# A change to a kernel

A Trainium2 kernel in Tile for eight cores. Each change is traced through the code before it is run; then its result is given, and at the end why.

## The inputs

From the reference program:

~~~python
kernel_name = 'mk_hybrid_d1_jaxref_r4_d2869d'
~~~

The reference program's inputs, by name, type and shape, before any split over the cores:

~~~text
L0_attn_a_x: bfloat16 [2, 1024, 512]
L0_attn_a_w_in: bfloat16 [2560, 512]
L0_attn_a_w_out: bfloat16 [512, 512]
L0_attn_b_Wq1: bfloat16 [512, 512]
L0_attn_b_Wq2: bfloat16 [512, 512]
L0_attn_b_Wk: bfloat16 [512, 512]
L0_attn_b_Wv: bfloat16 [512, 512]
L0_attn_b_Wlam: bfloat16 [512, 16]
L0_attn_b_Wo: bfloat16 [512, 512]
L0_ffn_w_gate_up: bfloat16 [4096, 512]
L0_ffn_w_proj: bfloat16 [512, 2048]
~~~

## The kernel

This version passes the check below. Parts that the changes do not touch are left out, as marked.

~~~python
import numpy as np
from concourse import mybir
import concourse.bass as bass
AF = mybir.ActivationFunctionType
ALU = mybir.AluOpType
AX = mybir.AxisListType
BF = mybir.dt.bfloat16
F32 = mybir.dt.float32
F16 = mybir.dt.float16
I32 = mybir.dt.int32
GROUPS = [list(range(8))]
RMS_EPS = 1.1920928955078125e-07
LN_EPS = 1e-5
NEG = -1.0e30
SCALE = 1.0 / float(np.sqrt(32.0))
def input_shard_spec():
    return {
        "L0_attn_a_x": ("core_a", ("core_b", "hbm"), None),
        "L0_attn_a_w_out": (("core_a", "core_b", "hbm"), None),
        "L0_ffn_w_gate_up": (("core_a", "core_b", "hbm"), None),
        "L0_ffn_w_proj": (None, ("core_a", "core_b", "hbm")),
    }
def bc(ap, shape):
    return ap.to_broadcast(shape)
class K:
    pass
def one(op):
    op()
    yield
def zipped(*gens):
    gens = list(gens)
    while gens:
        for g in list(gens):
            if next(g, 1) is not None:
                gens.remove(g)
RSQ = 64.0 / 9.0
def rsqrt(k, x, y, t, w):
    vec = k.nc.vector
# ... lines 39 to 58 left out
def layernorm(k, pool, src, xn, name):
    vec = k.nc.vector
    st = pool.tile([128, 6], F32, name=name + "_st")
    mv = pool.tile([128, 2], F32, name=name + "_mv")
    s = pool.tile([128, 4], F32, name=name + "_s")
# ... lines 64 to 72 left out
def transpose_tokens(k, psp, xn, dst, copy, name):
    nc = k.nc
    tp = psp.tile([128, 4, 128], F16, name=name + "_tp", tag="tp")
    for c in range(4):
        nc.tensor.transpose(tp[:, c, :], xn[:, c * 128:(c + 1) * 128], k.identh[:])
    copy(dst, tp[:])
class Quant:
    def __init__(self, k, pool, w, ng, name):
        self.k, self.w, self.ng = k, w, ng
        self.s = pool.tile([128, ng], F32, name=name + "_s")
        self.sc = pool.tile([128, ng], BF, name=name + "_sc")
        self.thr = pool.tile([128, ng], F32, name=name + "_thr")
        self.A = pool.tile([128, ng, 64], BF, name=name + "_A")
        self.T = pool.tile([128, ng, 64], BF, name=name + "_T")
        self.S = pool.tile([128, ng, 64], BF, name=name + "_S")
    def scales(self):
        self.k.nc.vector.tensor_reduce(self.s[:], self.w, axis=AX.X, op=ALU.add, apply_absolute_value=True)
        yield
        yield from self.thresholds()
    def scales_pool(self, sb):
        pool = self.k.nc.gpsimd
        t = sb.tile([128, self.ng, 32], F32, name="halved")
        pool.tensor_add(t[:], self.A[:, :, 0:32], self.A[:, :, 32:64])
        pool.tensor_add(t[:, :, 0:16], t[:, :, 0:16], t[:, :, 16:32])
        yield
        for n in (8, 4, 2):
            pool.tensor_add(t[:, :, 0:n], t[:, :, 0:n], t[:, :, n:2 * n])
        pool.tensor_add(self.s[:].unsqueeze(2), t[:, :, 0:1], t[:, :, 1:2])
        yield
    def scales_scalar(self):
        for g in range(self.ng):
            self.k.nc.scalar.activation(self.A[:, g, :], self.w[:, g, :], AF.Abs, accum_out=self.s[:, g:g + 1])
    def thresholds(self):
        vec = self.k.nc.vector
        vec.tensor_scalar(self.sc[:], self.s[:], 1.0 / 64.0, 1e-8, ALU.mult, ALU.max)
        yield
        vec.tensor_single_scalar(self.thr[:], self.sc[:], 0.501953125, ALU.mult)
        yield
        vec.tensor_single_scalar(self.thr[:].bitcast(I32), self.thr[:].bitcast(I32), -65536, ALU.bitwise_and)
        yield
    def spread(self):
        pool = self.k.nc.gpsimd
        pool.tensor_copy(self.T[:], bc(self.thr[:].unsqueeze(2), [128, self.ng, 64]))
        pool.tensor_copy(self.S[:], bc(self.sc[:].unsqueeze(2), [128, self.ng, 64]))
    def words(self, ap):
        return ap.rearrange("p g f -> p (g f)").bitcast(I32)
    def magnitude(self):
        self.k.nc.vector.tensor_single_scalar(self.words(self.A[:]), self.words(self.w), 0x7FFF7FFF, ALU.bitwise_and)
    def compare(self, eng):
        eng.tensor_tensor(self.T[:], self.A[:], self.T[:], ALU.is_gt)
    def scale(self, eng):
        eng.tensor_mul(self.T[:], self.T[:], self.S[:])
    def sign(self):
        self.k.nc.vector.scalar_tensor_tensor(self.words(self.T[:]), self.words(self.w), -2147450880, self.words(self.T[:]), ALU.bitwise_and, ALU.bitwise_or)
def warm(k, psp, n):
    ps = psp.tile([128, 512], F32, name="warm_ps", tag="mm")
    for _ in range(n):
        k.nc.tensor.matmul(ps[:], k.ident[:], bc(k.zeros[:].unsqueeze(1), [128, 4, 128]), start=True, stop=True)
class FFN:
    def __init__(self, k, pool):
        self.k, self.pool, self.pend = k, pool, []
        self.xt = [pool.tile([128, 4, 128], F16, name=f"f_xt{t}") for t in range(2)]
        self.h = [[pool.tile([128, 2, 128], BF, name=f"f_h{i}_{t}") for t in range(2)] for i in range(8)]
        self.hs = [[pool.tile([128, 2, 128], BF, name=f"f_hs{i}_{t}") for t in range(2)] for i in range(8)]
        self.ms = pool.tile([128, 2, 4], F32, name="f_ms")
        self.tiles = [(i, 4 * (i % 4) + 2 * (i // 4) + hb, hb) for i in range(8) for hb in range(2)]
    def transpose(self, psp, xn, t, copy):
        transpose_tokens(self.k, psp, xn, self.xt[t][:], copy, f"f{t}")
    def square(self, keep=0):
        while len(self.pend) > keep:
            i, t = self.pend.pop(0)
            self.k.nc.scalar.activation(self.hs[i][t][:], self.h[i][t][:], AF.Square)
    def hidden(self, psp, i, t):
        self.activate(i, t, self.multiply(psp, i, t))
    def multiply(self, psp, i, t):
        k, nc = self.k, self.k.nc
        j, R = i // 4, i % 4
        ps = psp.tile([128, 4, 128], F32, name="f_gu", tag="mm")
        for gu in range(2):
            for hb in range(2):
                for c in range(4):
                    nc.tensor.matmul(ps[:, 2 * gu + hb, :], k.wg[j][:, R + 4 * gu, c, hb * 128:(hb + 1) * 128], self.xt[t][:, c, :], start=(c == 0), stop=(c == 3))
        return ps
    def activate(self, i, t, ps):
        nc = self.k.nc
        th = self.pool.tile([128, 2, 128], BF, name="f_th", bufs=3)
        sg = self.pool.tile([128, 2, 128], BF, name="f_sg", bufs=3)
        nc.scalar.activation(th[:], ps[:, 0:2], AF.Tanh, scale=0.5)
        self.square(1)
        nc.vector.scalar_tensor_tensor(sg[:], th[:], 1.0, ps[:, 0:2], ALU.add, ALU.mult)
        nc.vector.tensor_mul(self.h[i][t][:], sg[:], ps[:, 2:4])
        self.pend.append((i, t))
    def project(self, psp, t, finish, split=False, mid=None, sums=3):
        for n, _ in enumerate(self.project_steps(psp, t, finish, split, sums)):
            if n == 3 and mid:
                mid()
    def project_steps(self, psp, t, finish, split=False, sums=3, cuts=(4, 8, 12)):
        k, nc, ms = self.k, self.k.nc, self.ms[:, t]
        po = psp.tile([128, 512], F32, name="f_po", tag="mm")
        def part(c0, c1, n0, n1):
            for n, (i, w, hb) in list(enumerate(self.tiles))[n0:n1]:
                nc.tensor.matmul(po[:, c0:c1], self.h[i][t][:, hb, :], k.wp[:, w // 2, (w % 2) * 512 + c0:(w % 2) * 512 + c1], start=(n == 0), stop=(n == 15))
        for n in range(4):
            if n == sums:
                self.square()
                pss = psp.tile([128, 1], F32, name="f_ss", tag="tp")
                for m, (i, w, hb) in enumerate(self.tiles):
                    nc.tensor.matmul(pss[:], self.hs[i][t][:, hb, :], k.onesc[:], start=(m == 0), stop=(m == 15))
                nc.vector.tensor_scalar(ms[:, 0:1], pss[:], RSQ / 2048.0, RSQ * 4.0 * RMS_EPS, ALU.mult, ALU.add)
                zipped(rsqrt(k, ms[:, 0:1], ms[:, 1:2], ms[:, 2:3], ms[:, 3:4]))
                yield
            if n < 3:
                part(0, 256 if split else 512, cuts[n - 1] if n else 0, cuts[n])
                yield
        if split:
            part(0, 256, cuts[2], 16)
            finish(po, ms[:, 1:2], 0, 256)
            po = psp.tile([128, 512], F32, name="f_po", tag="st")
            part(256, 512, 0, 16)
            finish(po, ms[:, 1:2], 256, 512)
        else:
            part(0, 512, cuts[2], 16)
            finish(po, ms[:, 1:2], 0, 512)
SHIFT_FIRST, SHIFT = 0.0, 40.0
LIFT = (SHIFT - SHIFT_FIRST) / SCALE
def attention_units():
    def piece(kt, pq, off):
        r0 = (kt + 1 - pq) // 2
        return (kt, r0, off, (4 - r0) * 128)
    def expand(us, b, pq):
        return [(b, pq, pr, [piece(kt, pq, off) for kt, off in u]) for u in us for pr in range(2)]
    early = [[(0, 0)], [(2, 0), (6, 384)]]
    late = {0: [[(1, 0), (5, 384)], [(4, 0), (3, 256)]], 1: [[(0, 0)], [(1, 0)], [(2, 0), (6, 384)], [(3, 0), (7, 384)], [(4, 0), (5, 256)]]}
    first = [expand(us, b, 0) for us, b in ((early, 0), (early, 1), (late[0], 0), (late[0], 1))]
    second = [[u for u in expand(late[1], b, 1) if u[2] == pr] for b in range(2) for pr in range(2)]
    return sum(first, []), sum(second, [])
class Attention:
    def __init__(self, k, sp, psp, q_r, k_r, km, v_r, y_s, bufs):
        self.k, self.sp, self.psp, self.q, self.kk, self.km, self.v, self.y, self.bufs = k, sp, psp, q_r, k_r, km, v_r, y_s, bufs
        first, second = attention_units()
        self.units = first + second
        self.half = len(first)
        self.narrow = 16
        self.plain = 8
        self.st, self.P, self.acc, self.part = {}, {}, {}, {}
        self.rall = sp.tile([128, 2, 2, 2, 4, 2], F32, name="rall")
        self.bad = sp.tile([128, 2, 32], BF, name="bad")
        self.flag = sp.tile([1, 2], I32, name="flag")
        self.todo = [u for b in range(2) for pr in range(2) for u in range(self.half) if self.units[u][0] == b and self.units[u][2] == pr]
        self.todo += range(self.half, len(self.units))
        self.left, self.spent = {}, bufs[:4]
        for u in self.todo:
            g = self.units[u][:3]
            self.left[g] = self.left.get(g, 0) + 1
    def scores(self, u):
        if u >= len(self.units):
            return
        nc, k = self.k.nc, self.k
        b, pq, pr, pieces = self.units[u]
        first = pq == 0 and pieces[0][0] == 0
        marks = [off for kt, r0, off, n in pieces if kt % 2 == pq and (first or u >= self.plain)]
        s = self.st[u] = self.psp.tile([128, 2, 512], F32, name="st", tag="st", bufs=3)
        for x, (kt, r0, off, n) in enumerate(pieces):
            for i in range(2):
                h, kr, kc = 2 * pr + i, 4 * b + kt // 2, slice((kt % 2) * 128, (kt % 2) * 128 + 128)
                if u < self.narrow:
                    rows, where = slice(32 * h, 32 * h + 32), dict(tile_position=(32 * h, 0))
                    keys = self.kk[rows, kr, kc]
                else:
                    rows, where = slice(0, 128), {}
                    keys = self.km[:, h, kr, kc]
                nc.tensor.matmul(s[:, i, off:off + n].rearrange("p (r f) -> p r f", f=128), keys, self.q[rows, 4 * b + r0:4 * b + 4, pq * 128:pq * 128 + 128], start=(x == 0), stop=(x == len(pieces) - 1 and not marks), **where)
        for x, off in enumerate(marks):
            for i in range(2):
                nc.tensor.matmul(s[:, i, off:off + 128], k.ident[:], k.lift[:, 0 if first else 1], start=False, stop=(x == len(marks) - 1))
    def probs(self, u):
        nc, k = self.k.nc, self.k
        b, pq, pr, pieces = self.units[u]
        s, n = self.st.pop(u), sum(x[3] for x in pieces)
        p = self.P[u] = self.bufs.pop(0)
        nc.scalar.activation(p[:, :, 0:n], s[:, :, 0:n], AF.Exp, scale=SCALE, bias=k.nshift[:])
        if u < self.plain and pieces[0][0]:
            for kt, r0, off, m in pieces:
                d = p[:, :, off:off + 128]
                nc.gpsimd.affine_select(out=d, in_=d, pattern=[[0, 2], [1, 128]], compare_op=ALU.is_ge, fill=0.0, base=0, channel_multiplier=-1)
    def values(self, last, count):
        nc = self.k.nc
        while self.todo and self.todo[0] <= last and count:
            u = self.todo.pop(0)
            count -= 1
            b, pq, pr, pieces = self.units[u]
            g = (b, pq, pr)
            start = g not in self.acc
            if start:
                self.acc[g] = self.psp.tile([128, 4, 2, 33], F32, name="acc", tag="mm" if pr and (b or not pq) else "acc", bufs=1)
            a, p = self.acc[g], self.P.pop(u)
            self.left[g] -= 1
            for x, (kt, r0, off, n) in enumerate(pieces):
                c = (2 * (kt % 2) + pr) * 33
                for R in range(r0, 4):
                    for i in range(2):
                        o = off + (R - r0) * 128
                        nc.tensor.matmul(a[:, R, i, :], p[:, i, o:o + 128], self.v[:, 4 * b + kt // 2, c:c + 33], start=(start and x == 0 and R == r0 and i == 0), stop=(not self.left[g] and x == len(pieces) - 1 and R == 3 and i == 1))
            if not any(p is w for w in self.spent):
                self.bufs.append(p)
            if not self.left[g]:
                self.combine(b, pq, pr)
                if pq or pr:
                    return
    def combine(self, b, pq, pr):
        vec, sp, a = self.k.nc.vector, self.sp, self.acc[b, pq, pr]
        ra = self.rall[:, pq, b, pr]
        vec.reciprocal(ra, a[:, :, :, 32])
        y = sp.tile([128, 4, 2, 32], F32, name=f"yp{pr}", tag=f"yp{pr}", bufs=2)
        if pr == 0:
            vec.tensor_mul(y[:], a[:, :, :, 0:32], bc(ra.unsqueeze(3), [128, 4, 2, 32]))
            self.part[b, pq] = y
            return
        r = sp.tile([128, 4, 2], F32, name="r", tag="r", bufs=2)
        vec.tensor_mul(r[:], ra, self.v[:, 4 * b:4 * b + 4, 132 + 2 * pq:134 + 2 * pq])
        vec.tensor_mul(y[:], a[:, :, :, 0:32], bc(r[:].unsqueeze(3), [128, 4, 2, 32]))
        vec.tensor_sub(self.y[pq][:, 4 * b:4 * b + 4, :], self.part[b, pq][:].rearrange("p r i f -> p r (i f)"), y[:].rearrange("p r i f -> p r (i f)"))
    def done(self, pq):
        return not any(self.units[u][1] == pq for u in self.todo)
    def check(self, pq):
        vec = self.k.nc.vector
        rv = self.rall[:, pq].rearrange("p b q r i -> p (b q r i)")
        vec.tensor_single_scalar(self.bad[:, 0], rv, 1e32, ALU.is_gt)
        vec.scalar_tensor_tensor(self.bad[:, 1], rv, 1e-35, self.bad[:, 0], ALU.is_lt, ALU.add)
    def count(self, pq, pf):
        k = self.k
        k.nc.tensor.matmul(pf, k.onesc[:], self.bad[:, 1], start=True, stop=True)
        k.nc.vector.tensor_reduce(self.flag[:, pq:pq + 1], pf, axis=AX.X, op=ALU.max)
def attention_true_max(k, tc, sp, big, wq, wk, score_tiles, pt, acc, q_r, k_r, v_r, y, pq):
    nc = k.nc
    qb, kb = wk[:, 0:1024].bitcast(F16), wk[:, 1024:2048].bitcast(F16)
    ss, mask = wq[:, 0:2048].bitcast(F32), wk[:, 2048:3072]
    vb = sp.tile([128, 4, 132], BF, name="vb")
    lb = sp.tile([128, 4, 2], BF, name="lb")
    yb = sp.tile([128, 4, 64], BF, name="yb")
    wide, p, ps = big[:, 0:1920], big[:, 2048:3072], big[:, 3072:4096]
    nc.gpsimd.memset(wide, 0.0)
    nc.gpsimd.affine_select(out=wide, in_=wide, pattern=[[-1, 1920]], compare_op=ALU.is_ge, fill=NEG, base=896, channel_multiplier=1)
    with tc.For_i(0, 2, name="batch") as b:
        nc.vector.tensor_copy(qb.rearrange("p (r f) -> p r f", r=4), q_r[:, bass.ds(b * 4, 4), :])
        nc.vector.tensor_copy(kb.rearrange("p (r f) -> p r f", r=4), k_r[:, bass.ds(b * 4, 4), :])
        nc.vector.tensor_copy(vb[:], v_r[:, bass.ds(b * 4, 4), 0:132])
        nc.vector.tensor_copy(lb[:], v_r[:, bass.ds(b * 4, 4), 132 + 2 * pq:134 + 2 * pq])
        with tc.For_i(0, 4, name="tile") as t:
            qt = sp.tile([128, 128], F16, name="qt")
            nc.vector.tensor_copy(qt[:], qb[:, bass.ds(t * 256 + pq * 128, 128)])
            nc.vector.tensor_copy(mask, wide[:, bass.ds(896 - pq * 128 - t * 256, 1024)])
            nm = sp.tile([128, 1], F32, name="nm")
            for j in range(4):
                for hf in range(2):
                    cols = slice(hf * 512, hf * 512 + 512)
                    nc.tensor.matmul(score_tiles[hf], qt[32 * j:32 * j + 32, :], kb[32 * j:32 * j + 32, cols], start=True, stop=True, tile_position=(32 * j, 0))
                    nc.vector.tensor_add(ss[:, cols], score_tiles[hf], mask[:, cols])
                nc.vector.tensor_reduce(nm[:], ss, axis=AX.X, op=ALU.max, negate=True)
                nc.vector.tensor_single_scalar(nm[:], nm[:], SCALE, ALU.mult)
                nc.scalar.activation(p, ss, AF.Exp, scale=SCALE, bias=nm[:])
                for kt in range(8):
                    nc.tensor.transpose(pt[:, kt * 128:kt * 128 + 128], p[:, kt * 128:kt * 128 + 128], k.ident[:])
                nc.scalar.copy(ps, pt)
                for kt in range(8):
                    c = (2 * (kt % 2) + j // 2) * 33
                    nc.tensor.matmul(acc[:, j, :], ps[:, kt * 128:kt * 128 + 128], vb[:, kt // 2, c:c + 33], start=(kt == 0), stop=(kt == 7))
            r = sp.tile([128, 4], F32, name="r")
            nc.vector.reciprocal(r[:], acc[:, :, 32])
            nc.vector.tensor_mul(r[:, 2:4].unsqueeze(1), r[:, 2:4].unsqueeze(1), lb[:, bass.ds(t, 1), :])
            yn = sp.tile([128, 4, 32], F32, name="yn")
            nc.vector.tensor_mul(yn[:], acc[:, :, 0:32], bc(r[:].unsqueeze(2), [128, 4, 32]))
            yt = sp.tile([128, 64], BF, name="yt")
            nc.vector.tensor_sub(yt[:], yn[:, 0:2].rearrange("p a f -> p (a f)"), yn[:, 2:4].rearrange("p a f -> p (a f)"))
            nc.vector.tensor_copy(yb[:, bass.ds(t, 1), :], yt[:].unsqueeze(1))
        nc.vector.tensor_copy(y[:, bass.ds(b * 4, 4), :], yb[:])
def kernel(tc, ins, outs):
    nc = tc.nc
    k = K()
    k.nc = nc
    x = ins["L0_attn_a_x"]
    out = outs[0]
    pid = nc.partition_id()
    vec, act, pool, pe = nc.vector, nc.scalar, nc.gpsimd, nc.tensor
    with tc.sbuf_pool(name="const", bufs=1) as cp:
        ident = cp.tile([128, 128], BF, name="ident")
        identh = cp.tile([128, 128], F16, name="identh")
        ones = cp.tile([128, 128], BF, name="ones")
        zeros = cp.tile([128, 128], BF, name="zeros")
        half = cp.tile([128, 1], F32, name="half")
        nshift = cp.tile([128, 1], F32, name="nshift")
        lift = cp.tile([128, 2, 128], BF, name="lift")
        k.onesc = cp.tile([128, 1], BF, name="onesc")
        selw = cp.tile([128, 28], BF, name="selw")
        selT = cp.tile([16, 512], BF, name="selT")
        k.ident, k.identh, k.zeros, k.nshift, k.lift = ident, identh, zeros, nshift, lift
        k.wg = [cp.tile([128, 8, 4, 256], BF, name=f"wg{j}") for j in range(2)]
        k.wp = cp.tile([128, 8, 1024], BF, name="wp")
        x2 = [cp.tile([128, 512], F32, name=f"x2_{t}") for t in range(2)]
        x3 = [cp.tile([128, 512], F32, name=f"x3_{t}") for t in range(2)]
        wpr = cp.tile([128, 4, 256], BF, name="wpr")
        Qp = Quant(k, cp, wpr[:].rearrange("p c (g f) -> p (c g) f", f=64), 16, "qp")
        wqn = cp.tile([128, 2, 4, 512], BF, name="wqn")
        wkn = cp.tile([128, 4, 512], BF, name="wkn")
        pT = cp.tile([128, 2, 512], BF, name="pT")
        xt0 = [cp.tile([128, 512], BF, name=f"xt0_{t}") for t in range(2)]
        fp = cp
        if True:
            sched = tc.manual_schedule()
            sched.__enter__()
            s1 = tc.sbuf_pool(name="s1", bufs=1)
            sp = s1.__enter__()
            p1 = tc.psum_pool(name="ps1", bufs=1)
            psp = p1.__enter__()
            class PS:
                @staticmethod
                def tile(shape, dt, name, tag):
                    tag = {"f_po": "tp", "f_ss": "mm"}.get(name, tag)
                    return psp.tile(shape, dt, name=name, tag=tag, bufs=2 if tag == "tp" else 6)
            wir = {y: sp.tile([64, 512], BF, name=f"wir{y}") for y in (3,)}
            wirr = sp.tile([64, 5, 512], BF, name="wirr")
            wor = sp.tile([64, 512], BF, name="wor")
            wgr = cp.tile([128, 4, 512], BF, name="wgr")
            order = (3, 1, 2, 0, 4, 5)
            winS = {y: sp.tile([128, 4, 64], BF, name=f"winS{y}") for y in order}
            winG = {y: sp.tile([128, 8, 4, 64], BF, name=f"winG{y}") for y in order}
            def fl(t):
                return t[:].rearrange("p c f -> p (c f)")
            wiv = ins["L0_attn_a_w_in"].rearrange("(y q) d -> q y d", y=5)
            nc.sync.dma_start(out=wir[3][:], in_=wiv[bass.ds(pid * 64, 64), 3])
            for t in range(2):
                nc.sync.dma_start(out=xt0[t][:], in_=x.rearrange("b (t p) d -> t p (b d)", p=128)[t])
            nc.sync.dma_start(out=wirr[:, 0:3], in_=wiv[bass.ds(pid * 64, 64), 0:3])
            nc.sync.dma_start(out=wirr[:, 4], in_=wiv[bass.ds(pid * 64, 64), 4])
            nc.sync.dma_start(out=wgr[:], in_=ins["L0_ffn_w_gate_up"].rearrange("(c p) d -> p c d", p=128))
            nc.sync.dma_start(out=wor[:], in_=ins["L0_attn_a_w_out"][:, :])
            pool.memset(k.onesc[:], 1.0)
            first = sp.tile([128, 1], F32, name="first")
            act.activation(first[:], k.onesc[:], AF.Exp)
            pool.memset(ones[:], 1.0)
            pool.affine_select(out=ident[:], in_=ones[:], pattern=[[-1, 128]], compare_op=ALU.is_equal, fill=0.0, base=0, channel_multiplier=1)
            pool.tensor_copy(identh[:], ident[:])
            pool.memset(half[:], 0.5)
            pool.memset(nshift[:], -SHIFT)
            pool.memset(zeros[:], 0.0)
            d1 = [sp.tile([128, 8, 64], F32, name=f"d1_{i}") for i in range(2)]
            pool.affine_select(out=selw[:], in_=ones[:, 0:28], pattern=[[-32, 28]], compare_op=ALU.is_ge, fill=0.0, base=12 * 32, channel_multiplier=1)
            pool.affine_select(out=selw[:], in_=selw[:], pattern=[[32, 28]], compare_op=ALU.is_ge, fill=0.0, base=31 - 12 * 32, channel_multiplier=-1)
            pool.memset(selT[:], 1.0)
            pool.affine_select(out=selT[:], in_=selT[:], pattern=[[1, 512]], compare_op=ALU.is_ge, fill=0.0, base=0, channel_multiplier=-32)
            pool.affine_select(out=selT[:], in_=selT[:], pattern=[[-1, 512]], compare_op=ALU.is_ge, fill=0.0, base=31, channel_multiplier=32)
            cw = tc.collective(replica_groups=GROUPS, shared_outs=[winG[y][:] for y in order], sems=6, stream="w")
            cc_ = cw.__enter__()
            def send(y):
                n_ = order.index(y)
                src = wor[:] if y == 5 else wir[3][:] if y == 3 else wirr[:, y, :]
                tp = PS.tile([128, 4, 64], BF, name="wtp", tag="tp")
                for kk in range(4):
                    pe.transpose(tp[:, kk, :], src[:, kk * 128:(kk + 1) * 128], ident[0:64, 0:64])
                act.copy(winS[y][:], tp[:])
                inc = cc_.remote_dma_broadcast_einops(winG[y][:].rearrange("p r c f -> p r (c f)"), winS[y][:].rearrange("p c f -> p (c f)"), remote_sem=cc_.sems[n_], repeat="R p f -> S p R f")
                cc_.wait_inc(cc_.sems[n_], inc, acquire=[winG[y][:]])
            warm(k, PS, 4)
            send(3)
            warm(k, PS, 3)
            send(1)
            send(2)
            warm(k, PS, 7)
            xn = [sp.tile([128, 512], F16, name=f"l0_xn{t}") for t in range(2)]
            xnT = sp.tile([128, 4, 256], F16, name="l0_xt")
# ... lines 443 to 447 left out
            def proj(y):
                ph = []
                for hf in range(2):
                    ps = PS.tile([128, 2, 256], F32, name=f"pj{y}", tag="mm")
                    ph.append(ps)
                    for c in range(2):
                        for kk in range(4):
                            for h in range(2):
                                pe.matmul(ps[64 * h:64 * h + 64, c, :], winG[y][:, 2 * (2 * hf + c) + h, kk, :], xnT[:, kk, :], start=(kk == 0), stop=(kk == 3), tile_position=(0, 64 * h))
                return ph
# ... lines 458 to 462 left out
            def fill0():
                Qg[0].magnitude()
                yield
                Qg[0].compare(vec)
                yield
            zipped(fill0())
            def halves(shape, dt, name):
                return [sp.tile(shape, dt, name=f"{name}{i}") for i in range(2)]
# ... lines 471 to 473 left out
            L = halves([128, 8, 64], F32, "L")
# ... lines 475 to 483 left out
            for y in (0, 4, 5):
                send(y)
            cw.__exit__(None, None, None)
            halving = Qg[1].scales_pool(sp)
            next(halving)
# ... lines 489 to 499 left out
            cs = sp.tile([128, 32], F32, name="cs")
# ... lines 501 to 507 left out
            pm = PS.tile([128, 2, 16], F32, name="pm", tag="tp")
# ... lines 509 to 511 left out
            mq = sp.tile([128, 32], F32, name="mq")
            rq = halves([128, 32], F32, "rq")
            rw = sp.tile([128, 32], F32, name="rw")
            rqb = sp.tile([128, 32], BF, name="rqb")
            def state(i):
                eng = (vec, pool)[i]
                eng.tensor_mul(kt[i][:], kt[i][:], v[i][:])
                yield
                eng.tensor_mul(wgt[i][:], kt[i][:], wgt[i][:])
                yield
                vec.tensor_tensor_scan(fl(L[i]), fl(a[i]), wgt[i][:], 0.0, ALU.mult, ALU.add)
                yield
                vec.tensor_copy(cs[:, 8 * i:8 * i + 8], pre[i][:, :, 63])
                vec.tensor_copy(cs[:, 16 + 8 * i:24 + 8 * i], L[i][:, :, 63])
                yield
            def rms():
                vec.tensor_scalar(mq[:], pm[:].rearrange("p t h -> p (t h)"), 1.0 / 32.0, RMS_EPS, ALU.mult, ALU.add)
                yield
                yield from rsqrt(k, mq[:], rq[0][:], rq[1][:], rw[:])
                vec.tensor_copy(rqb[:], rq[0][:])
                yield
            zipped(state(0))
            zipped(state(1))
            ev = sp.tile([128, 8, 32], F32, name="ev")
# ... lines 536 to 539 left out
            cc_.wait_inc(cc_.sems[0], inc, acquire=[ev[:]])
            ce.__exit__(None, None, None)
            g1 = halves([128, 512], BF, "g1")
            gn = halves([128, 512], BF, "gn")
# ... lines 544 to 551 left out
            dP = sp.tile([128, 4, 33], F32, name="dP")
            dL = sp.tile([128, 4, 33], F32, name="dL")
            E = sp.tile([128, 4, 33], F32, name="E")
            evv = ev[:].rearrange("p r (z c h) -> p z c r h", z=2, c=4)
            cin = sp.tile([128, 4, 4], F32, name="cin")
# ... lines 557 to 580 left out
            gT = [cp.tile([128, 4, 256], BF, name=f"gT{j}") for j in range(2)]
            def gather(j, between=None):
                qv = Qg[j].T[:].rearrange("p (c g) f -> p c (g f)", c=2)
                tp = PS.tile([128, 4, 256], BF, name="gtp", tag="tp")
                for cc in range(2):
                    for kk in range(4):
                        pe.transpose(tp[:, kk, cc * 128:(cc + 1) * 128], qv[:, cc, kk * 128:(kk + 1) * 128], ident[:])
                if between:
                    between()
                act.copy(gT[j][:], tp[:])
                inc = cc_.remote_dma_broadcast_einops(k.wg[j][:].rearrange("p r c f -> p r (c f)"), gT[j][:].rearrange("p c f -> p (c f)"), remote_sem=cc_.sems[j], repeat="R p f -> S p R f")
                cc_.wait_inc(cc_.sems[j], inc, acquire=[k.wg[j][:]])
            M = halves([128, 8, 64], F32, "M")
            qm = halves([128, 512], BF, "qm")
            y1 = halves([128, 2, 256], BF, "y1")
            for i in (1, 0):
                (pool if i else vec).tensor_mul(M[i][:], pre[i][:], bc(cin[:, 2 * i:2 * i + 2].rearrange("p c h -> p (c h)").unsqueeze(2), [128, 8, 64]))
            for i, n in enumerate(("L0_attn_b_Wq1", "L0_attn_b_Wq2")):
                act.dma_start(out=wqn[:, i], in_=ins[n].rearrange("(c p) d -> p c d", p=128))
            rqT = sp.tile([16, 256], BF, name="rqT")
            prt = PS.tile([16, 256], BF, name="prt", tag="tp")
            pb = [PS.tile([128, 2, 256], F32, name=f"pb{i}", tag="mm") for i in range(2)]
            def spread_rms():
                warm(k, PS, 3)
                for tt in range(2):
                    pe.transpose(prt[:, tt * 128:(tt + 1) * 128], rqb[:, tt * 16:(tt + 1) * 16], ident[:])
                act.copy(rqT[:], prt[:])
# ... lines 608 to 612 left out
            po = [PS.tile([128, 512], F32, name=f"po1_{t}", tag="mm") for t in range(2)]
            def outproj(y, start, stop, tts=(0, 1), cs=range(4)):
                for tt in tts:
                    for c in cs:
                        pe.matmul(po[tt][:], y(c, tt), winG[5][:, :, c, :], start=(start and c == 0), stop=(stop and c == 3))
            outproj(lambda c, tt: gv[c // 2][:, c % 2, tt * 128:(tt + 1) * 128], True, False)
            for i in range(2):
# ... lines 620 to 626 left out
            def pre1(tt):
                if tt == 1:
                    Qg[1].sign()
                vec.tensor_add(x2[tt][:], po[tt][:], xt0[tt][:])
                return x2[tt]
            Qp.scales_scalar()
            f_xn = [fp.tile([128, 512], F16, name=f"f_xn{t}") for t in range(2)]
            zipped(layernorm(k, fp, pre1(0)[:], f_xn[0][:], "f_ln0"), Qp.thresholds())
            Qp.spread()
            zipped(layernorm(k, fp, pre1(1)[:], f_xn[1][:], "f_ln1"), one(lambda: Qp.compare(vec)))
            s1.__exit__(None, None, None)
            att = tc.sbuf_pool(name="att", bufs=1, reuse_waits="tile")
            ap = att.__enter__()
            wq = ap.tile([128, 4, 8, 128], BF, name="wq")
            wk = ap.tile([128, 4, 8, 4, 32], BF, name="wk")
            q_s = [ap.tile([128, 8, 128], F16, name=f"q_s{t}") for t in range(2)]
            k_s = [ap.tile([128, 8, 128], F16, name=f"k_s{t}") for t in range(2)]
            v_s = ap.tile([128, 8, 136], BF, name="v_s")
            q_r = ap.tile([128, 8, 256], F16, name="q_r")
            k_r = ap.tile([128, 8, 256], F16, name="k_r")
            km = ap.tile([128, 4, 8, 256], F16, name="km")
            v_r = ap.tile([128, 8, 136], BF, name="v_r")
            y_s = [ap.tile([128, 8, 64], BF, name=f"y_s{t}") for t in range(2)]
            y_r = [ap.tile([128, 8, 64], BF, name=f"y_r{t}") for t in range(2)]
            wv = ap.tile([128, 4, 512], BF, name="wv")
            wo = ap.tile([128, 4, 512], BF, name="wo")
            wl = ap.tile([128, 4, 16], BF, name="wl")
            mark = ap.tile([1, 16], BF, name="mark")
            def load_weights():
                nc.sync.dma_start(out=wv[:], in_=ins["L0_attn_b_Wv"].rearrange("(c p) d -> p c d", p=128))
                nc.sync.dma_start(out=wl[:], in_=ins["L0_attn_b_Wlam"].rearrange("(c p) d -> p c d", p=128))
                nc.sync.dma_start(out=wo[:], in_=ins["L0_attn_b_Wo"].rearrange("(c p) d -> p c d", p=128))
                pool.memset(v_s[:, :, 0:132].rearrange("p s (a f) -> p s a f", f=33)[:, :, :, 32:33], 1.0)
            def gather_b():
                gather(1)
                cf.__exit__(None, None, None)
            def quant_b():
                Qp.scale(pool)
                for i in range(2):
                    pool.tensor_copy(wk[:, :, :, i, :], wkn[:, :, (i // 2) * 256:(i // 2) * 256 + 256].rearrange("p c (s f) -> p c s f", s=8))
            def quant_c():
                Qp.sign()
            def quant_d():
                qpv = Qp.T[:].rearrange("p (c g) f -> p c (g f)", c=4)
                tp = PS.tile([128, 2, 512], BF, name="ptp", tag="tp")
# ... lines 672 to 676 left out
                cp_.wait_inc(cp_.sems[0], inc, acquire=[k.wp[:]])
                cm.__exit__(None, None, None)
                for i in range(2):
                    pool.tensor_copy(wq[:, :, :, i * 64:(i + 1) * 64], wqn[:, i].rearrange("p c (s f) -> p c s f", s=8))
# ... lines 681 to 687 left out
            def weights():
                nc.sync.dma_start(out=mark[:], in_=f1.h[0][1][0:1, 0, 0:16])
                load_weights()
            xn2 = [fp.tile([128, 512], F16, name=f"l2_xn{t}") for t in range(2)]
            xb = [fp.tile([128, 4, 128], F16, name=f"l2_xt{t}") for t in range(2)]
            def finish1(tt):
                def finish(po, r, c0, c1):
                    vec.scalar_tensor_tensor(x3[tt][:], po[:], r, x2[tt][:], ALU.mult, ALU.add)
                    zipped(layernorm(k, fp, x3[tt][:], xn2[tt][:], f"l2_{tt}"))
                return finish
# ... lines 698 to 716 left out
            tl = fp.tile([128, 2, 16], F32, name="tl")
            ca = tc.collective(replica_groups=GROUPS, shared_outs=[q_r[:], k_r[:], v_r[:]], sems=5, stream="a")
            cc_ = ca.__enter__()
            wkv = wk[:].rearrange("p c s a f -> p c s (a f)")
            s3 = tc.sbuf_pool(name="s3", bufs=1, reuse_waits="tile")
            sp = s3.__enter__()
            class PS2:
                @staticmethod
                def tile(shape, dt, name, tag="mm"):
                    return psp2.tile(shape, dt, name=name, tag=tag if tag == "acc" else "mm", bufs=1)
            class PS3:
                @staticmethod
                def tile(shape, dt, name, tag):
                    return psp2.tile([128, 4, 512], dt, name=name, tag="st", bufs=3)[:, :, 0:128]
            def two(t):
                return t[:].rearrange("p (i g) f -> p i (g f)", i=2)
            early = [wqn[:, i, 2 * j:2 * j + 2] for i in range(2) for j in range(2)] + [w[:, 2 * j:2 * j + 2] for w in (wkn, wgr) for j in range(2)]
            early += [two(t) for t in (Qp.A, Qp.S, Qg[1].A, Qg[1].S, Qp.T, Qg[1].T, gT[0], gT[1], wpr)] + [pT[:]]
            def project_qk(tt, w, s, hf, tag="mm"):
                ps = (PS2 if tt else PS).tile([128, 4, 128], F32, name="pqk", tag=tag)
                for i in range(4):
                    for c in range(4):
                        pe.matmul(ps[:, i, :], w[:, c, hf * 4 + i, :], xb[tt][:, c, :], start=(c == 0), stop=(c == 3))
                if tt == 0 and hf == 1:
                    act.copy(s[tt][:, 4:6, :], ps[:, 0:2])
                    vec.tensor_copy(s[tt][:, 6:8, :], ps[:, 2:4])
                else:
                    (act.copy if tt == 0 else vec.tensor_copy)(s[tt][:, hf * 4:hf * 4 + 4, :], ps[:])
            def exchange(n_, tt, s, d):
                inc = cc_.remote_dma_broadcast_einops(d[:, :, tt * 128:(tt + 1) * 128], s[tt][:], remote_sem=cc_.sems[2 * n_ + tt], rearrange="R p S f -> S p R f")
                cc_.wait_inc(cc_.sems[2 * n_ + tt], inc, acquire=[d[:, :, tt * 128:(tt + 1) * 128]])
            def spread_keys(tt, h, copy):
                rows, cols = slice(32 * h, 32 * h + 32), slice(tt * 128, tt * 128 + 128)
                copy(km[rows, h, :, cols], k_r[rows, :, cols])
            def project_v(tt):
                pl = PS2.tile([128, 16], F32, name="pl", tag="mm")
                for c in range(4):
                    pe.matmul(pl[:], xb[tt][:, c, :], wl[:, c, :], start=(c == 0), stop=(c == 3))
                pv = PS2.tile([128, 512], F32, name="pv2", tag="acc")
                for c in range(4):
                    pe.matmul(pv[:], xb[tt][:, c, :], wv[:, c, :], start=(c == 0), stop=(c == 3))
                yield
                act.activation(tl[:, tt, :], pl[:], AF.Tanh, scale=0.5)
                for hf in range(2):
                    vec.tensor_copy(v_sv[:, :, tt, hf, 0:32], pv[:, hf * 256:hf * 256 + 256].rearrange("p (s f) -> p s f", s=8))
                vec.tensor_scalar(v_sl[:, :, tt, :], tl[:, tt, :].rearrange("p (s h) -> p s h", s=8), 0.5, 0.5, ALU.mult, ALU.add)
            transpose_tokens(k, PS, xn2[0], xb[0][:], act.copy, "l20")
            next(project1)
            f1.square()
            for n_, (w, s, d) in enumerate(((wkv, k_s, k_r), (wq[:], q_s, q_r))):
                for hf in range(2):
                    project_qk(0, w, s, hf)
                exchange(n_, 0, s, d)
            for h in range(4):
                spread_keys(0, h, pool.tensor_copy)
            zipped(project1)
            p1.__exit__(None, None, None)
            p2 = tc.psum_pool(name="ps2", bufs=1, reuse_waits="tile")
            psp2 = p2.__enter__()
            at = Attention(k, sp, psp2, q_r, k_r, km, v_r, y_s, early)
            for u in range(3):
                at.scores(u)
            at.probs(0)
            v0 = project_v(0)
            next(v0)
            at.scores(3)
            at.probs(1)
            transpose_tokens(k, PS3, xn2[1], xb[1][:], vec.tensor_copy, "l21")
            at.probs(2)
            zipped(v0)
            at.scores(4)
            project_qk(1, wkv, k_s, 0, "mm")
            at.scores(5)
            at.probs(3)
            project_qk(1, wkv, k_s, 1, "acc")
            exchange(0, 1, k_s, k_r)
            at.scores(6)
            at.probs(4)
            at.scores(7)
            at.probs(5)
            v1 = project_v(1)
            next(v1)
            at.scores(8)
            at.probs(6)
            at.scores(9)
            at.probs(7)
            zipped(v1)
            inc = cc_.remote_dma_broadcast_einops(v_r[:], v_s[:], remote_sem=cc_.sems[4], rearrange="R p S f -> S p R f")
            cc_.wait_inc(cc_.sems[4], inc, acquire=[v_r[:]])
            project_qk(1, wq[:], q_s, 0, "mm")
            at.scores(10)
            at.probs(8)
            at.scores(11)
            at.probs(9)
            project_qk(1, wq[:], q_s, 1, "acc")
            exchange(1, 1, q_s, q_r)
            ca.__exit__(None, None, None)
            at.scores(12)
            at.probs(10)
            at.scores(13)
            for h in range(4):
                spread_keys(1, h, (vec, pool)[h // 2].tensor_copy)
            f2 = f1
            x5 = [sp.tile([128, 512], BF, name=f"x5_{t}") for t in range(2)]
            yT2 = [sp.tile([128, 4, 128], BF, name=f"yT2_{t}") for t in range(2)]
            po3 = {}
            def correct(tt, score_tiles, pt, acc):
                sched.__exit__(None, None, None)
                nbad = nc.values_load(at.flag[0:1, tt:tt + 1], min_val=0, max_val=128)
                with tc.If(nbad > 0):
                    with tc.sbuf_pool(name=f"s3b{tt}", bufs=1) as sp2:
                        attention_true_max(k, tc, sp2, wqn[:].rearrange("p a c f -> p (a c f)"), wq[:].rearrange("p c s f -> p (c s f)"), wk[:].rearrange("p c s a f -> p (c s a f)"), score_tiles(), pt(), acc(), q_r, k_r, v_r, y_s[tt], tt)
                return tc.manual_schedule()
            def send_y(tt):
                with tc.collective(replica_groups=GROUPS, shared_outs=[y_r[tt][:]], sems=1, stream="a") as cc_:
                    inc = cc_.remote_dma_broadcast_einops(y_r[tt][:], y_s[tt][:], remote_sem=cc_.sems[0], rearrange="R p S f -> S p R f")
                    cc_.wait_inc(cc_.sems[0], inc, acquire=[y_r[tt][:]])
            def turn_y(psp, tt, copy):
                yf = y_r[tt][:].rearrange("p r f -> p (r f)")
                tp = psp.tile([128, 4, 128], BF, name="ytp", tag="tp")
                for c in range(4):
                    pe.transpose(tp[:, c, :], yf[:, c * 128:(c + 1) * 128], ident[:])
                copy(yT2[tt][:], tp[:])
            def outproj_y(psp, tt):
                po = psp.tile([128, 512], F32, name="po3", tag="mm")
                for c in range(4):
                    pe.matmul(po[:], yT2[tt][:, c, :], wo[:, c, :], start=(c == 0), stop=(c == 3))
                    if c == 1:
                        yield
                vec.tensor_add(x2[tt][:], po[:], x3[tt][:])
                yield
                for n, _ in enumerate(layernorm(k, fp, x2[tt][:], f_xn[tt][:], f"f_ln{tt}")):
                    if n in (0, 3, 7):
                        yield
            N, H = len(at.units), at.half
            step = None
            for u in range(11, N):
                at.probs(u)
                if step is None and at.done(0):
                    at.check(0)
                    step = u
                late = u - step if step is not None else -1
                if late == 4:
                    free = psp2.tile([128, 2, 512], F32, name="st", tag="st", bufs=3)
                    sched = correct(0, lambda: [free[:, 0], free[:, 0]], lambda: PS2.tile([128, 1024], BF, name="fpt", tag="mm")[:], lambda: free[:, 1, 0:132].rearrange("p (j f) -> p j f", j=4))
                    sched.__enter__()
                    send_y(0)
                at.scores(u + 3)
                if late == 2:
                    at.count(0, PS2.tile([1, 32], F32, name="pf", tag="mm")[:])
                if u >= 12:
                    at.values(u - 1, 4 if step is None else 2)
                if late == 7:
                    turn_y(PS2, 0, vec.tensor_copy)
                    tail = outproj_y(PS2, 0)
                if late > 7:
                    next(tail, 0)
                if late == 14:
                    f2.transpose(PS2, f_xn[0], 0, vec.tensor_copy)
            class PS:
                @staticmethod
                def tile(shape, dt, name, tag):
                    if name in ("f_gu", "f_ss") or tag == "st":
                        t = psp2.tile([128, 2, 512], F32, name=name, tag="st", bufs=3)[:, 0]
                        return t.rearrange("p (a b) -> p a b", a=shape[1]) if len(shape) == 3 else t[:, 0:shape[1]]
                    return psp2.tile(shape, dt, name=name, tag="mm" if tag == "tp" else "acc", bufs=1)
            gu = [f2.multiply(PS, 0, 0)]
            while at.todo:
                at.values(N, N)
            at.check(1)
            gu.append(f2.multiply(PS, 1, 0))
            f2.activate(0, 0, gu[0])
            gu.append(f2.multiply(PS, 2, 0))
            at.count(1, PS2.tile([1, 32], F32, name="pf", tag="mm")[:])
            f2.activate(1, 0, gu[1])
            gu.append(f2.multiply(PS, 3, 0))
            f2.activate(2, 0, gu[2])
            free = psp2.tile([128, 2, 512], F32, name="st", tag="st", bufs=3)
            sched = correct(1, lambda: [free[:, 0], free[:, 0]], lambda: PS2.tile([128, 1024], BF, name="fpt", tag="mm")[:], lambda: free[:, 1, 0:132].rearrange("p (j f) -> p j f", j=4))
            sched.__enter__()
            send_y(1)
            f2.activate(3, 0, gu[3])
            for i in range(4, 8):
                newest = f2.multiply(PS, i, 0)
                if i == 7:
                    zipped(rest)
                f2.activate(i, 0, newest)
                if i == 4:
                    turn_y(PS, 1, act.copy)
                if i == 5:
                    rest = outproj_y(PS, 1)
                    next(rest)
                    next(rest)
                    next(rest)
                if i == 6:
                    next(rest)
            pieces = ((0, 0, 512), (1, 0, 256), (1, 256, 512))
            wk_ = wk[:].rearrange("p c s a f -> p (c s a f)")
            every = [wq[:].rearrange("p c s f -> p (c s f)").rearrange("p (r f) -> p r f", r=8)]
            every += [wk_[:, 2048 * i:2048 * i + 2048].rearrange("p (r f) -> p r f", r=8) for i in range(2)]
            ce = tc.collective(replica_groups=GROUPS, shared_outs=every, sems=3, stream="a")
            cc_ = ce.__enter__()
            ov = out.rearrange("b t d -> (b t) d").rearrange("(r t p) d -> t p r d", t=2, p=128)
            def finish2(tt):
                def finish(po, r, c0, c1):
                    n_ = pieces.index((tt, c0, c1))
                    vec.scalar_tensor_tensor(x5[tt][:, c0:c1], po[:, c0:c1], r, x2[tt][:, c0:c1], ALU.mult, ALU.add)
                    inc = cc_.remote_dma_broadcast_einops(every[n_], x5[tt][:, c0:c1], remote_sem=cc_.sems[n_], repeat="R p f -> S p R f")
                    cc_.wait_inc(cc_.sems[n_], inc, acquire=[every[n_]])
                return finish
            f2.project(PS, 0, finish2(0), mid=lambda: f2.transpose(PS, f_xn[1], 1, act.copy))
            for i in range(8):
                f2.hidden(PS, i, 1)
            f2.project(PS, 1, finish2(1), split=True)
            ce.__exit__(None, None, None)
            for n_, (tt, c0, c1) in enumerate(pieces):
                nc.sync.dma_start(out=ov[tt, :, :, c0:c1], in_=every[n_])
            sched.__exit__(None, None, None)
        p2.__exit__(None, None, None)
        s3.__exit__(None, None, None)
        att.__exit__(None, None, None)
~~~

## The check

Each version is built for the chip and then run in the instruction-level simulator with its race detector on. The run must end, and the outputs must be finite and agree with the reference within bounds. A version can fail by a data race, a semaphore race, a deadlock, NaN or inf, wrong values, a read of memory that it has not written, or a refusal by the build. The simulator fills memory that was never written with NaN and refuses most reads of bytes that still belong to an earlier tile. Tile gives a tile its slot at its first write; tiles of one tag take their slots in the order in which the code first writes them, while other ready work may be reordered; a deadlock over slots is found when the kernel is built.

## Change 1, to the kernel above

~~~diff
--- before.py
+++ after.py
@@ -264,7 +264,7 @@
             g = (b, pq, pr)
             start = g not in self.acc
             if start:
-                self.acc[g] = self.psp.tile([128, 4, 2, 33], F32, name="acc", tag="mm" if pr and (b or not pq) else "acc", bufs=1)
+                self.acc[g] = self.psp.tile([128, 4, 2, 33], F32, name="acc", tag="mm" if pr and not pq else "acc", bufs=1)
             a, p = self.acc[g], self.P.pop(u)
             self.left[g] -= 1
             for x, (kt, r0, off, n) in enumerate(pieces):
@@ -297,7 +297,7 @@
     def check(self, pq):
         vec = self.k.nc.vector
         rv = self.rall[:, pq].rearrange("p b q r i -> p (b q r i)")
-        vec.tensor_single_scalar(self.bad[:, 0], rv, 1e32, ALU.is_gt)
+        vec.tensor_single_scalar(self.bad[:, 0], rv, -1.0, ALU.is_gt)
         vec.scalar_tensor_tensor(self.bad[:, 1], rv, 1e-35, self.bad[:, 0], ALU.is_lt, ALU.add)
     def count(self, pq, pf):
         k = self.k
~~~

### Trace

1. Hunks. (a) `values`: the tag of an accumulator `[128, 4, 2, 33]` F32 (1056 bytes, one bank) is "mm" for pr=1, pq=0 only. Against `pr and (b or not pq)`, the one group that moves is (b,pq,pr) = (1,1,1), from "mm" to "acc"; both tags have bufs=1. (b) `check`: `bad[:, 0]` becomes `rv > -1.0`, with no new buffer; it feeds `bad[:, 1]`, `flag` and `tc.If(nbad > 0)`.

2. Order of groups. Each early/late piece list is expanded by pr: first = 4 × 4 = 16 units, second = 2 × 2 × 5 = 20, so N=36. The groups at pq=1 are 16–20 (0,1,0), 21–25 (0,1,1), 26–30 (1,1,0), 31–35 (1,1,1). Trips: u=12 takes 0,2,8,10; u=13 takes 1,3,9,11; u=14 takes 4,6,12; u=15 takes 14,5,7,13; u=16 takes 15. At u=17 `done(0)` holds and step=17. From there each trip takes unit u-1; u=31 takes 30 and combines (1,1,0); u=32 takes 31 and starts (1,1,1); 35 follows in `at.values(N, N)`.

3. Could two "acc" tiles wait on each other? The last user before u=32 is (1,1,0), whose readers (`vec.reciprocal(ra, ...)` and `vec.tensor_mul(y[:], a[...])`) were issued at u=31. PE waits for those DVE reads, which need only matmuls already issued. Between u=32 and the end of (1,1,1), `PS2` tiles are "mm" (ytp, po3, f0_tp) and f_gu takes "st". The next "acc" tile is po3 of `outproj_y(PS, 1)`, after `combine`. No cycle arises.

4. Does "mm" lose an order that something needs? After f0_tp (u=31) comes pf of `at.count(1, ...)`, which reads `bad`, made after combine(1,1,1). It merely loses one predecessor. The first matmul of (1,1,1) keeps `start=True` in its bank, so stale bits are cleared.

5. Hunk (b) values. `rv` holds reciprocals of positive sums, so every comparison gives 1. `bad[:, 1]` = (rv < 1e-35) + 1 = 1 for ordinary sums. `count` sums 128 partitions: 128 in all 32 columns, and `flag` = 128. `values_load(..., min_val=0, max_val=128)` is met at its limit. So the branch is taken for both pq on every core, and `attention_true_max` actually determines `y_s`.

6. Is its scratch free? `wqn` gave the first four P buffers; `self.spent = bufs[:4]` keeps them from returning, and units 0–3 are consumed by u=13. `wq` and `wk` were last read by `project_qk(1, ...)` before the loop. The later remote writes into `every` (the same bytes) belong to collective `ce`, entered after `correct(1)`, with `every` declared as `shared_outs`.

7. PSUM in the branch. At u=21 scores 22 and 23 hold two "st" slots and `probs(21)` has read the third, which `free` takes. fpt takes "mm" after pf; the open accumulator (0,1,0) sits in "acc", untouched. At pq=1, gu[3] holds one slot, gu[0..2] are activated. Different row tiles j write `free[:, 0]`, but a DVE `tensor_add` reads it between each pair, so no two meet; PSUM's warning about row tiles in one bank is thereby satisfied.

8. Does the branch compute the same result? `wide` keeps 0 where 896 + p - col >= 0; a slice from 896 - pq·128 - t·256 allows key c <= t·256 + pq·128 + p. Limits: start 0 at t=3, pq=1; end 1920 at t=0, pq=0: in bounds. Heads: j = 2·pr+i, `c = (2 * (kt % 2) + j // 2) * 33`, as in `values`. `r[:, 2:4]` times lambda from columns 132+2pq, then yn[0:2] - yn[2:4]: as in `combine`. The acc groups j run one after another; the Trainium skill's PSUM page says first_mm clears bits, not data, so finished columns stay.

9. Unwritten reads? `ss`, `mask`, `p`, `pt`, `ps` are each fully written before being read (2 × 512 columns, 8 × 128). `vb` includes the ones column from `v_r`. `q_r`, `k_r`, `v_r` are complete, since `ca` exited before the loop. pt is 1024 bf16 = 2048 bytes, one bank.

10. Types: bf16 transposes with bf16 `ident`, F16 scores on both sides, one PSUM input per DVE operation. `y[:, bass.ds(b * 4, 4), :]` precedes `send_y`, which reads `y_s` through tracked tiles.

11. Weighing: no fault found. The riskiest new access is the fallback's write of `y_s` and its scratch in `wqn` and `wq`/`wk`; the tracked tiles, the spent list (for `wqn`) and the late entry of `ce` (for `wq`/`wk`) close it. Left-out lines do not decide this. The forecast is a pass, with some doubt because a seldom-run branch now executes.

Verdict before the run: it passes the check (chance of passing: 84 in 100).

### Result

The version passed the check.

## Why change 1 passed

A near version deadlocked:

~~~text
concourse.bass_interp.DeadlockException: Deadlock detected!
Tile f0_tp_2291 (needed by I-2292, InstMatmult from kernel.py::77) is waiting for a slot of tag 'mm' of pool 'ps2' (bufs=1); all of that tag's slots are held by acc_2282.
If the tiles on a line above must be live at the same time, raise bufs= for their tag or give some of them another tag.
Core 0, ins I-2293, InstMatmult from kernel.py::77 deadlocked waiting for instruction I-2292, InstMatmult from kernel.py::77 to start in instruction I-2293
Core 0, ins I-2294, InstMatmult from kernel.py::77 deadlocked waiting for instruction I-2292, InstMatmult from kernel.py::77 to start in instruction I-2294
[cut]
~~~

From that version to this one:

~~~diff
--- before.py
+++ after.py
@@ -265,5 +265,5 @@
             start = g not in self.acc
             if start:
-                self.acc[g] = self.psp.tile([128, 4, 2, 33], F32, name="acc", tag="mm" if pr and (b or not pq) else "acc", bufs=1)
+                self.acc[g] = self.psp.tile([128, 4, 2, 33], F32, name="acc", tag="mm" if pr and not pq else "acc", bufs=1)
             a, p = self.acc[g], self.P.pop(u)
             self.left[g] -= 1
@@ -298,5 +298,5 @@
         vec = self.k.nc.vector
         rv = self.rall[:, pq].rearrange("p b q r i -> p (b q r i)")
-        vec.tensor_single_scalar(self.bad[:, 0], rv, 1e32, ALU.is_gt)
+        vec.tensor_single_scalar(self.bad[:, 0], rv, -1.0, ALU.is_gt)
         vec.scalar_tensor_tensor(self.bad[:, 1], rv, 1e-35, self.bad[:, 0], ALU.is_lt, ALU.add)
     def count(self, pq, pf):
@@ -866,5 +866,5 @@
                     at.count(0, PS2.tile([1, 32], F32, name="pf", tag="mm")[:])
                 if u >= 12:
-                    at.values(u - 1, 3 if step is None else 2)
+                    at.values(u - 1, 4 if step is None else 2)
                 if late == 7:
                     turn_y(PS2, 0, vec.tensor_copy)
~~~

The change could most easily break at the one-slot PSUM tags. `f2.transpose(PS2, f_xn[0], 0, vec.tensor_copy)` at `late == 14` first writes f0_tp in "mm", while an accumulator keeps its slot until `combine` reads it.

With `at.values(u - 1, 3 if step is None else 2)` the pq=0 units end at u=17, so step=18 and `late == 14` falls at u=32. That trip's `values` takes unit 31 first, opening group (1,1,1). The old tag put it in "mm", and units 32 to 35 come later in the code. This fits the message: f0_tp_2291 waits for the slot held by acc_2282 (that group's tile: every other accumulator tagged "mm" has combined by u=17).

Two lines now prevent it. With count 4, step=17, so f0_tp is written at u=31, before (1,1,1) opens; this already protected the passing kernel. And `tag="mm" if pr and not pq else "acc"` puts (1,1,1) in "acc", free after (1,1,0) combines at u=31. The count alone is the printed kernel, which passed the check; the tag alone should suffice too (not run).

The slot rule comes from the message. Threshold -1.0 sends both halves through `attention_true_max`, whose mask, heads and scratch hold.

On a chip. No chip run of this version is shown, and a pass in the simulator leaves that open.

The trace in hindsight. The forecast was right. Steps 2 and 3 decided the slots, steps 5 to 9 the forced fallback.

Step 3 is false at "Between u=32 and the end of (1,1,1), `PS2` tiles are "mm" (ytp, po3, f0_tp)". With step=17, ytp is written at u=24, po3 at u=25 and f0_tp at u=31, all before u=32; step 4 itself gives u=31. The conclusion that no cycle arises stands.

Step 9 gives a wrong reason at "since `ca` exited before the loop". `cc_.wait_inc` itself only declares the count and holds no engine; this core's later reads of the buffers named in `acquire=` (`k_r`, `q_r`, `v_r`), the branch's among them, wait for it. The branch therefore still reads complete data.

The result settles the doubt about the seldom-run branch in the simulator only. No step about the slots rested on left-out lines; the ones column of step 9 is set in `load_weights`, whose caller `weights` is called only in left-out lines.

To carry over. When an accumulator's tag or the units consumed per trip change, recount the trip where each other tile of that one-slot tag is first written, and check that no accumulator still lacking later matmuls holds the slot.
